# A change to a kernel

A Trainium2 kernel in Tile for eight cores. Each change is traced through the code before it is run; then its result is given, and at the end why.

## The inputs

From the reference program:

~~~python
kernel_name = 'mk_decoder_postln_d1_seqx_r4_1db7b8'
~~~

The reference program's inputs, by name, type and shape, before any split over the cores:

~~~text
x: bfloat16 [8, 512, 256]
ctx_1024: bfloat16 [8, 512, 256]
L0_attn_Wq: bfloat16 [256, 256]
L0_attn_Wkv: bfloat16 [256, 512]
L0_attn_q_g: bfloat16 [16]
L0_attn_q_b: bfloat16 [16]
L0_attn_k_g: bfloat16 [16]
L0_attn_k_b: bfloat16 [16]
L0_attn_Wwin: bfloat16 [256, 32]
L0_attn_bwin: bfloat16 [32]
L0_attn_Wout: bfloat16 [256, 256]
L0_ffn_router_w: bfloat16 [8, 256]
L0_ffn_expert_w1: bfloat16 [8, 1024, 256]
L0_ffn_expert_w2: bfloat16 [8, 256, 1024]
~~~

## The kernel

This version passes the check below.

~~~python
import concourse.bass as bass
import concourse.tile as tile
from concourse import mybir
from concourse.libnrt import PhysicalAddress, get_dma_mask_from_physical, logical_to_physical_core_id
F32 = mybir.dt.float32
BF = mybir.dt.bfloat16
AF = mybir.ActivationFunctionType
OP = mybir.AluOpType
AX = mybir.AxisListType
CORES = ("core_a", "core_b", "hbm")
NW = 17
KB = 48
EPS = 1e-5
def input_shard_spec():
    return {"x": (CORES, None, None), "ctx_1024": (CORES, None, None)}
def kernel(tc, ins, outs):
    nc = tc.nc
    ins = {k: (v[:] if len(v.shape) == 1 else v[:, :] if len(v.shape) == 2 else v[:, :, :]) for k, v in ins.items()}
    x = ins["x"].flatten_outer_dims()
    ctx = ins["ctx_1024"].flatten_outer_dims()
    out = outs[0][:, :, :]
    V, S, G, T, SY = nc.vector, nc.scalar, nc.gpsimd, nc.tensor, nc.sync
    with tc.sbuf_pool(name="cst", bufs=1) as C, \
         tc.sbuf_pool(name="wk", bufs=2) as W, \
         tc.psum_pool(name="ps", bufs=1) as PS, \
         tc.tile_pool(name="dr", bufs=1, space=bass.MemoryType.DRAM) as DR:
        class Banks:
            def __init__(self, banks):
                self.use(banks)
            def use(self, banks):
                self.banks, self.n = banks, 0
            def __call__(self, dt=F32):
                b = self.banks[self.n % len(self.banks)]
                self.n += 1
                return PS.tile([128, 512] if dt == F32 else [128, 1024], dt, tag=f"b{b}", name=f"b{b}")
        ps = Banks(list(range(8)))
        class Pinned:
            def __init__(self, engine):
                self.engine = engine
            def __getattr__(self, name):
                call = getattr(self.engine, name)
                return lambda *a, **k: tc.keep_in_program_order(call(*a, **k))
        V, S, T, SY = Pinned(nc.vector), Pinned(nc.scalar), Pinned(nc.tensor), Pinned(nc.sync)
        xT = C.tile([128, 2, 512], BF, name="xT")
        SY.dma_start(out=xT[:], in_=x[:, :], transpose=True)
        wkv = C.tile([128, 2, 512], BF, name="wkv")
        nc.scalar.dma_start(out=wkv[:], in_=ins["L0_attn_Wkv"].rearrange("(k p) n -> p k n", p=128))
        wwin = C.tile([128, 2, 32], BF, name="wwin")
        nc.scalar.dma_start(out=wwin[:], in_=ins["L0_attn_Wwin"].rearrange("(k p) n -> p k n", p=128))
        bwin = C.tile([1, 32], BF, name="bwin")
        nc.scalar.dma_start(out=bwin[:], in_=ins["L0_attn_bwin"].unsqueeze(0))
        wq = C.tile([128, 2, 256], BF, name="wq")
        SY.dma_start(out=wq[:], in_=ins["L0_attn_Wq"].rearrange("(k p) n -> p k n", p=128))
        gb4 = C.tile([16, 4], BF, name="gb4")
        with nc.allow_non_contiguous_dma(reason="four 16-vectors"):
            for i, nm in enumerate(["k_g", "k_b", "q_g", "q_b"]):
                SY.dma_start(out=gb4[:, i:i + 1], in_=ins["L0_attn_" + nm].unsqueeze(1))
        ident = C.tile([128, 128], BF, name="ident")
        V.memset(ident[:], 1.0)
        G.affine_select(ident[:], ident[:], pattern=[[-1, 128]], compare_op=OP.is_equal, fill=0.0, base=0, channel_multiplier=1)
        every = C.tile([128, 8, 4, 256], BF, name="every")
        flat = every[:].rearrange("p r t n -> p (r t n)")
        vr = flat[:, 0:2176].rearrange("p (b n) -> p b n", b=16)
        z = flat[:, 2176:3328].bitcast(F32).rearrange("p (t w h) -> p t w h", t=4, w=9)
        neg = flat[:, 3328:4096]
        lnc = flat[:, 4096:5120].bitcast(F32)
        rsc = flat[:, 5120:5632]
        ones = C.tile([128, 128], BF, name="ones")
        V.memset(ones[:], 1.0)
        busy = Banks([7])()
        for _ in range(32):
            T.matmul(busy[:, 0:128], ones[:], ones[:], start=True, stop=True)
        V.memset(neg, -1e9)
        bm = C.tile([128, 8, 16], BF, name="bm")
        V.memset(bm[:], 1.0 / 16)
        G.affine_select(bm[:], bm[:], pattern=[[-16, 8], [0, 16]], compare_op=OP.is_ge, fill=0.0, base=0, channel_multiplier=1)
        G.affine_select(bm[:], bm[:], pattern=[[16, 8], [0, 16]], compare_op=OP.is_ge, fill=0.0, base=15, channel_multiplier=-1)
        bmf = bm[:].rearrange("p a b -> p (a b)")
        cm = C.tile([128, 128], BF, name="cm")
        V.tensor_sub(cm[:], ident[:], bmf)
        epsc = C.tile([128, 1], F32, name="epsc")
        V.memset(epsc[:], EPS)
        nhalf = C.tile([128, 1], F32, name="nhalf")
        V.memset(nhalf[:], -0.5)
        rr = C.tile([128, 9], F32, name="rr")
        G.iota(rr[:], pattern=[[1, 9]], base=0, channel_multiplier=0, allow_small_or_imprecise_dtypes=True)
        bmc = C.tile([128, 32], BF, name="bmc")
        V.memset(bmc[:], 0.0)
        V.tensor_copy(bmc[:, 0:8], bm[:, :, 0])
        ex = C.tile([128, 4, 128], BF, name="ex")
        for n in range(4):
            V.tensor_copy(ex[:, n].rearrange("p (a b) -> p a b", a=8), ident[:, 32 * n:32 * n + 8].unsqueeze(2).broadcast_to([128, 8, 16]))
        hm = C.tile([128, 4], F32, name="hm")
        V.tensor_add(hm[:], bm[:, 0:4, 0], bm[:, 4:8, 0])
        V.tensor_scalar(hm[:], hm[:], 16.0, None, OP.mult)
        rep = C.tile([16, 8, 16], BF, name="rep")
        V.tensor_copy(rep[:], ident[0:16, 0:16].unsqueeze(1).broadcast_to([16, 8, 16]))
        zr = C.tile([8, 16, 17], BF, name="zr")
        V.memset(zr[:], 0.0)
        V.memset(zr[:, :, 16], 1.0)
        km = C.tile([128, 2, 4, 528], BF, name="km")
        V.memset(km[:, :, :, 0:8], 0.0)
        V.memset(km[:, :, :, 520:528], 0.0)
        vs = C.tile([128, 4, 2, 8, 17], BF, name="vs")
        V.memset(vs[:, :, :, :, 16], 1.0)
        eb = C.tile([128, 4, 16, 64], BF, name="eb")
        (G.memset(eb[:].rearrange("p a b c -> p (a b c)").bitcast(F32), 0.0))
        tiny = C.tile([128, 1], F32, name="tiny")
        S.activation(tiny[:], ones[:, 0:1], AF.Silu)
        pd = DR.tile([512, KB * 16], BF, name="pd")
        vd = DR.tile([528, 272], BF, name="vd")
        for t in range(4):
            S.dma_start(out=pd[t * 128:(t + 1) * 128, :], in_=neg)
        SY.dma_start(out=vd[0:8, :], in_=zr[:].rearrange("p h d -> p (h d)"))
        SY.dma_start(out=vd[520:528, :], in_=zr[:].rearrange("p h d -> p (h d)"))
        ctxT = C.tile([128, 2, 512], BF, name="ctxT")
        SY.dma_start(out=ctxT[:], in_=ctx[:, :], transpose=True)
        xtok = C.tile([128, 4, 256], BF, name="xtok")
        SY.dma_start(out=xtok[:], in_=x.rearrange("(t p) n -> p t n", p=128))
        ctok = C.tile([128, 4, 256], BF, name="ctok")
        SY.dma_start(out=ctok[:], in_=ctx.rearrange("(t p) n -> p t n", p=128))
        wout = C.tile([128, 2, 256], BF, name="wout")
        SY.dma_start(out=wout[:], in_=ins["L0_attn_Wout"].rearrange("(k p) n -> p k n", p=128))
        rw8 = C.tile([8, 256], BF, name="rw8")
        SY.dma_start(out=rw8[:], in_=ins["L0_ffn_router_w"])
        qn = C.tile([128, 2, 512], BF, name="qn")
        hbuf = C.tile([128, 2, 8, 256], BF, name="hbuf")
        hb2 = hbuf[:].rearrange("p a b c -> p a (b c)")
        cen, tm = [hb2[:, i].rearrange("p (n s) -> p n s", n=4) for i in range(2)]
        sqs = {}
        def project(i, c):
            wt = (wkv, wq)[i]
            p = ps()
            for k in range(2):
                T.matmul(p[:], wt[:, k, c * 128: (c + 1) * 128], xT[:, k, :], start=(k == 0), stop=(k == 1))
            s_ = W.tile([128, 512], BF, tag="silu", name="silu", bufs=4)
            S.activation(s_[:], p[:], AF.Silu)
            return s_
        def center(n, s_):
            pc = ps()
            T.matmul(pc[:], cm[:], s_[:], start=True, stop=True)
            if n < 2:
                V.tensor_copy(cen[:, n], pc[:])
            else:
                S.activation(cen[:, n], pc[:], AF.Copy)
            sq = W.tile([128, 512], BF, tag="sq", name="sq", bufs=4)
            V.tensor_tensor(sq[:], cen[:, n], cen[:, n], OP.mult)
            sqs[n] = sq
        sk = [project(0, c) for c in range(2)]
        pw = ps()
        for t in range(4):
            for k in range(2):
                T.matmul(pw[:, t * 32:(t + 1) * 32], xT[:, k, t * 128:(t + 1) * 128], wwin[:, k, :], start=(k == 0), stop=False)
            T.matmul(pw[:, t * 32:(t + 1) * 32], ones[0:1, :], bwin[:], start=False, stop=True)
        wp = C.tile([128, 4, 32], F32, name="wp")
        S.activation(wp[:], pw[:, 0:128].rearrange("p (t n) -> p t n", t=4), AF.Silu)
        sq_ = [project(1, c) for c in range(2)]
        th = C.tile([128, 4, 32], F32, name="th")
        S.activation(th[:], wp[:], AF.Tanh, scale=0.5)
        center(0, sk[0])
        wid = C.tile([128, 4, 16], F32, name="wid")
        V.tensor_scalar(wid[:], th[:, :, 0:16], 4.0, 4.5, OP.mult, OP.add)
        shp = C.tile([128, 4, 16], F32, name="shp")
        V.tensor_scalar(shp[:], th[:, :, 16:32], 4.75, 5.25, OP.mult, OP.add)
        pen = C.tile([128, 4, NW, 16], BF, name="pen")
        pb = C.tile([128, 4, KB, 16], BF, name="pb")
        def slopes(t):
            zt = z[:, t:t + 2]
            V.tensor_tensor(zt, wid[:, t:t + 2].unsqueeze(2).broadcast_to([128, 2, 9, 16]),
                            rr[:].unsqueeze(1).unsqueeze(3).broadcast_to([128, 2, 9, 16]), OP.subtract)
            V.tensor_tensor(zt, zt, shp[:, t:t + 2].unsqueeze(2).broadcast_to([128, 2, 9, 16]), OP.mult)
        def penalties(t):
            V.tensor_scalar(pen[:, t:t + 2, 8:17], z[:, t:t + 2], -1.0, 5000.0, OP.add, OP.mult)
            V.tensor_copy(pen[:, t:t + 2, 0:8], pen[:, t:t + 2, 16:8:-1])
            for u in (t, t + 1):
                dst = bass.AP(pd.tensor, pd.offset + u * 128 * KB * 16, [[32 * KB * 16, 4], [(KB + 1) * 16, 32], [1, NW * 16]])
                SY.dma_start(out=dst, in_=pen[:, u].rearrange("p w h -> p (w h)"))
        def band(t):
            SY.dma_start(out=pb[:, t:t + 2].rearrange("p t k h -> p t (k h)"), in_=pd[t * 128:(t + 2) * 128, :].rearrange("(t p) n -> p t n", p=128))
        slopes(0)
        center(1, sk[1])
        center(2, sq_[0])
        S.activation(z[:, 0:2], z[:, 0:2], AF.Tanh, scale=0.5)
        center(3, sq_[1])
        penalties(0)
        slopes(2)
        for t in range(0, 4, 2):
            p = ps()
            for j in range(2):
                for k in range(2):
                    T.matmul(p[:, j * 256:(j + 1) * 256], xT[:, k, (t + j) * 128:(t + j + 1) * 128], wkv[:, k, 256:512], start=(k == 0), stop=(k == 1))
            for j in range(2):
                S.activation(vs[:, t + j, :, :, 0:16].rearrange("p i j d -> p j i d"),
                             p[:, j * 256:(j + 1) * 256].rearrange("p (j i d) -> p j i d", j=8, i=2), AF.Silu)
        SY.dma_start(out=vd[8:520, :].rearrange("(t p) n -> p t n", p=128), in_=vs[:].rearrange("p t i j d -> p t (i j d)"))
        band(0)
        for i in range(2):
            vsrc = bass.AP(vd.tensor, vd.offset + 136 * i, [[272, KB], [32 * 272, 16], [1, 136]])
            SY.dma_start(out=vr[64 * i:64 * i + KB], in_=vsrc)
        gbf = C.tile([128, 4], F32, name="gbf")
        pg = ps()
        T.matmul(pg[:, 0:4], rep[:].rearrange("p a b -> p (a b)"), gb4[:], start=True, stop=True)
        V.tensor_scalar(gbf[:, 2:4], pg[:, 2:4], 0.25, None, OP.mult)
        V.tensor_copy(gbf[:, 0:2], pg[:, 0:2])
        bh = C.tile([128, 4], F32, name="bh")
        V.tensor_scalar(bh[:], hm[:], gbf[:, 1:2], None, OP.mult)
        pv = ps()
        for n in range(4):
            T.matmul(pv[32 * n:32 * n + 32, :], bmc[:], sqs[n][:], start=True, stop=True)
        S.activation(lnc, pv[:], AF.Ln, bias=epsc[:])
        def ranged(lo, hi, banks):
            w = hi - lo
            ps = Banks(banks)
            S.activation(rsc[:, lo:hi], lnc[:, lo:hi], AF.Exp, scale=-0.5)
            for c in range(2):
                pr = ps()
                for i in range(2):
                    n = 2 * i + c
                    T.matmul(pr[:, i * w:(i + 1) * w], ex[:, n, :], rsc[:, lo:hi], start=True, stop=True)
                for i in range(2):
                    n = 2 * i + c
                    V.scalar_tensor_tensor(tm[:, n, lo:hi], pr[:, i * w:(i + 1) * w], gbf[:, 2 * i:2 * i + 1], cen[:, n, lo:hi], OP.mult, OP.mult)
                for v in (2, 3, 0, 1):
                    if v == 2 or (v == 1 and lo == 0):
                        S.activation(km[:, c, v, 8 + lo:8 + hi], tm[:, c, lo:hi], AF.Identity, bias=bh[:, v:v + 1], scale=hm[:, v:v + 1])
                    else:
                        (G if v == 3 else V).tensor_scalar(km[:, c, v, 8 + lo:8 + hi], tm[:, c, lo:hi], gbf[:, 1:2], hm[:, v:v + 1], OP.add, OP.mult)
                V.tensor_scalar(qn[:, c, lo:hi], tm[:, 2 + c, lo:hi], gbf[:, 3:4], None, OP.add)
        ranged(0, 144, [5, 6])
        S.activation(z[:, 2:4], z[:, 2:4], AF.Tanh, scale=0.5)
        penalties(2)
        band(2)
        V, S, T, SY = nc.vector, nc.scalar, nc.tensor, nc.sync
        w1T = C.tile([128, 8, 2, 1024], BF, name="w1T")
        w2T = C.tile([128, 8, 8, 256], BF, name="w2T")
        for e in range(8):
            for dst, nm in ((w1T, "w1"), (w2T, "w2")):
                d = SY.dma_start(out=dst[:, e], in_=ins["L0_ffn_expert_" + nm][e], transpose=True)
                tc.keep_in_program_order(d)
        cneg = C.tile([128, 128], BF, name="cneg")
        G.memset(cneg[:], 0.0)
        G.affine_select(cneg[:], cneg[:], pattern=[[-1, 128]], compare_op=OP.is_ge, fill=-1e10, base=0, channel_multiplier=1)
        rw = C.tile([128, 2, 8], F32, name="rw")
        rwm = C.tile([8, 1], F32, name="rwm")
        V.tensor_reduce(rwm[:], rw8[:], AX.X, OP.add)
        V.tensor_scalar(rwm[:], rwm[:], 1.0 / 256, None, OP.mult)
        rwc = C.tile([8, 256], F32, name="rwc")
        V.tensor_scalar(rwc[:], rw8[:], rwm[:], None, OP.subtract)
        identf = C.tile([128, 128], F32, name="identf")
        G.tensor_copy(identf[:], ident[:])
        prw = ps()
        for k in range(2):
            T.transpose(prw[:, k * 8:(k + 1) * 8], rwc[:, k * 128:(k + 1) * 128], identf[0:8, 0:8])
        V.tensor_copy(rw[:], prw[:, 0:16].rearrange("p (k e) -> p k e", k=2))
        mean = C.tile([128, 128], BF, name="mean")
        G.memset(mean[:], 1.0 / 256)
        pm = ps()
        for k in range(2):
            T.matmul(pm[:], mean[:], ctxT[:, k, :], start=(k == 0), stop=(k == 1))
        for k in range(2):
            V.tensor_tensor(ctxT[:, k], ctxT[:, k], pm[:], OP.subtract)
        tri = C.tile([128, 128], BF, name="tri")
        G.memset(tri[:], 1.0)
        G.affine_select(tri[:], tri[:], pattern=[[1, 128]], compare_op=OP.is_ge, fill=0.0, base=0, channel_multiplier=-1)
        io = C.tile([128, 256], BF, name="io")
        G.iota(io[:], pattern=[[1, 256]], base=1, channel_multiplier=0, allow_small_or_imprecise_dtypes=True)
        tw = C.tile([128, 4, 8, 2], BF, name="tw")
        for j in range(2):
            G.iota(tw[:, j::2, :, 0], pattern=[[0, 2], [0, 8]], base=128 * j + 1, channel_multiplier=1, allow_small_or_imprecise_dtypes=True)
        Mk = C.tile([128, 4, 8], BF, name="Mk")
        x2h = C.tile([128, 4, 256], BF, name="x2h")
        x2l = C.tile([128, 4, 256], BF, name="x2l")
        ybuf = C.tile([128, 2, 2, 256], BF, name="ybuf")
        yT = C.tile([128, 2, 2, 256], BF, name="yT")
        G.memset(yT[:].rearrange("p a b c -> p (a b c)").bitcast(F32), 0.0)
        G.memset(ybuf[:].rearrange("p a b c -> p (a b c)").bitcast(F32), 0.0)
        mine = C.tile([128, 4, 256], BF, name="mine")
        def ln_stats(src):
            st = W.tile([128, 6], F32, tag="bst", name="bst", bufs=4)
            mv = W.tile([128, 2], F32, tag="bmv", name="bmv", bufs=4)
            V.bn_stats(st[:], src)
            V.bn_aggr(mv[:], st[:])
            r = W.tile([128, 1], F32, tag="r2", name="r2", bufs=4)
            V.tensor_scalar(r[:], mv[:, 1:2], EPS, None, OP.add)
            G.tensor_tensor(r[:], r[:], nhalf[:], OP.pow)
            return mv, r
        def norm(dst, src, mv, r, eng=V):
            eng.tensor_scalar(dst, src, mv[:, 0:1], r[:], OP.subtract, OP.mult)
        def transpose2(ps, dst, src, dt=BF):
            p = ps(dt=dt)
            for k in range(2):
                T.transpose(p[:, k * 128:(k + 1) * 128], src[:, k * 128:(k + 1) * 128], (ident if dt == BF else identf)[:])
            S.activation(dst, p[:, 0:256].rearrange("p (k n) -> p k n", k=2), AF.Copy)
        under_way = []
        busy = Banks([7])()
        def warm(*srcs):
            for src in srcs:
                T.matmul(busy[:, 0:src.shape[-1]], ident[:], src, start=True, stop=True)
        def attn(t):
            ps = Banks([2 * t, 2 * t + 1] if t < 2 else [4, 5]) if t < 3 else Banks([6, 5])
            E = eb[:, t].rearrange("p (c g j) k -> p g c j k", c=2, g=2)
            pbt = pb[:, t].rearrange("p k (c g j) -> p g c j k", c=2, g=2)
            mx = W.tile([128, 2, 8], BF, tag="mx", name="mx", bufs=4)
            scs = []
            for g in range(2):
                sc = ps()
                scs.append(sc)
                T.matmul(sc[:, 0:384].rearrange("p (c j k) -> p c j k", c=2, j=4), ident[:], pbt[:, g], start=True, stop=True)
                for c in range(2):
                    for b in range(4):
                        o = t * 128 + b * 32
                        T.matmul(sc[b * 32:(b + 1) * 32, c * 192:(c + 1) * 192].rearrange("p (j k) -> p j k", j=4),
                                 qn[64 * g:64 * g + 64, c, o:o + 32], km[64 * g:64 * g + 64, c, :, o:o + KB],
                                 start=False, stop=True, skip_group_check=True)
            for g in range(2):
                s3 = scs[g][:, 0:384].rearrange("p (h k) -> p h k", k=KB)
                V.tensor_reduce(mx[:, g], s3, AX.X, OP.max, negate=True)
                T.matmul(scs[g][:, 0:384], ident[:], mx[:, g].unsqueeze(2).broadcast_to([128, 8, KB]),
                         start=False, stop=True, skip_group_check=True)
                for c in range(2):
                    S.activation(E[:, g, c, :, 0:KB], scs[g][:, c * 192:(c + 1) * 192].rearrange("p (j k) -> p j k", j=4), AF.Exp)
                yield
            E = eb[:, t]
            pt = ps(dt=BF)
            at = W.tile([128, 8, 128], BF, tag="at", name="at", bufs=3)
            for u in range(2):
                for j in range(4 * u, 4 * u + 4):
                    T.transpose(pt[:, j * 128:(j + 1) * 128], E[:, 2 * j:2 * j + 2, :].rearrange("p a k -> p (a k)"), ident[:])
            for u in range(2):
                S.activation(at[:, 4 * u:4 * u + 4], pt[:, u * 512:u * 512 + 512].rearrange("p (j n) -> p j n", j=4), AF.Copy)
            warm(*[E[:, 8 * u:8 * u + 8, :].rearrange("p a k -> p (a k)") for u in range(2)])
            yield
            pos = [ps(), ps()]
            for j in range(8):
                for i in range(2):
                    for b in range(4):
                        T.matmul(pos[i][b * 32:(b + 1) * 32, j * 17:(j + 1) * 17], at[64 * i:64 * i + KB, j, b * 32:(b + 1) * 32],
                                 vr[64 * i:64 * i + KB, 4 * t + b, j * 17:(j + 1) * 17], start=True, stop=True)
            yield
            warm(at[:, 0:4].rearrange("p j n -> p (j n)"))
            ri = W.tile([128, 2, 8], F32, tag="ri", name="ri", bufs=4)
            ob = W.tile([128, 8, 2, 16], BF, tag="ob", name="ob", bufs=4)
            for i in range(2):
                po3 = pos[i][:, 0:136].rearrange("p (h d) -> p h d", d=17)
                V.reciprocal(ri[:, i], po3[:, :, 16])
                V.tensor_tensor(ob[:, :, i], po3[:, :, 0:16], ri[:, i].unsqueeze(2).broadcast_to([128, 8, 16]), OP.mult)
            yield
            oT = W.tile([128, 2, 128], BF, tag="oT", name="oT", bufs=4)
            transpose2(ps, oT[:], ob[:].rearrange("p j i d -> p (j i d)"))
            pz = ps()
            for c in range(2):
                T.matmul(pz[:, 0:256], oT[:, c, :], wout[:, c, :], start=(c == 0), stop=(c == 1))
            yield
            tz = W.tile([128, 256], F32, tag="tz", name="tz", bufs=2)
            S.activation(tz, pz[:, 0:256], AF.Tanh, scale=0.5)
            V.scalar_tensor_tensor(tz, tz, 1.0, pz[:, 0:256], OP.add, OP.mult)
            y1 = W.tile([128, 256], F32, tag="y1", name="y1", bufs=3)
            V.scalar_tensor_tensor(y1[:], tz, 0.5, xtok[:, t, :], OP.mult, OP.add)
            yield
            y1b = W.tile([128, 256], BF, tag="y1b", name="y1b", bufs=4)
            S.activation(y1b[:], y1[:], AF.Copy)
            y1T = W.tile([128, 2, 128], BF, tag="y1T", name="y1T", bufs=4)
            transpose2(ps, y1T[:], y1b[:])
            warm(y1b[:], y1b[:])
            mv, r = ln_stats(y1[:])
            yield
            n = (t + 1) * 128
            pq = ps()
            for k in range(2):
                T.matmul(pq[:, 0:n], y1T[:, k, :], ctxT[:, k, 0:n], start=(k == 0), stop=False)
            T.matmul(pq[:, n - 128:n], ident[:], cneg[:], start=False, stop=True)
            warm(y1T[:].rearrange("p k n -> p (k n)"))
            ss = W.tile([128, 1], F32, tag="ss", name="ss", bufs=4)
            m = W.tile([128, 1], F32, tag="m", name="m", bufs=4)
            V.tensor_reduce(m[:], pq[:, 0:n], AX.X, OP.max, negate=True)
            r16 = W.tile([128, 1], F32, tag="r16", name="r16", bufs=4)
            V.tensor_scalar(r16[:], r[:], 1.0 / 16, None, OP.mult)
            V.tensor_tensor(m[:], m[:], r16[:], OP.mult)
            yield
            P = W.tile([128, 512], BF, tag="P", name="P", bufs=3)
            S.activation(P[:, 0:n], pq[:, 0:n], AF.Exp, bias=m[:], scale=r16[:], accum_out=ss[:])
            x1 = W.tile([128, 256], F32, tag="x1", name="x1", bufs=4)
            nb = W.tile([128, 1], F32, tag="nb", name="nb", bufs=4)
            V.scalar_tensor_tensor(nb[:], mv[:, 0:1], -1.0, r[:], OP.mult, OP.mult)
            S.activation(x1[:], y1[:], AF.Identity, bias=nb[:], scale=r[:])
            yield
            pt = ps(dt=BF)
            for i in range(t + 1):
                T.transpose(pt[:, i * 128:(i + 1) * 128], P[:, i * 128:(i + 1) * 128], ident[:])
            PT = W.tile([128, 512], BF, tag="PT", name="PT", bufs=2)
            S.activation(PT[:, 0:n], pt[:, 0:n], AF.Copy)
            warm(P[:, 0:n])
            def keep_hot(n):
                if t in (1, 2) or t == 3 and not len(passed) < 4 and not under_way:
                    warm(*[PT[:, 0:256]] * n)
            passed.add(t)
            if len(passed) == 4:
                S.activation(W.tile([128, 1], BF, tag="gl", name="gl")[:], PT[:, n - 1:n], AF.Gelu)
            pa = ps()
            for i in range(t + 1):
                T.matmul(pa[:, 0:256], PT[:, i * 128:(i + 1) * 128], ctok[:, i, :], start=(i == 0), stop=(i == t))
            keep_hot(5)
            yield
            y2 = W.tile([128, 256], F32, tag="y2", name="y2", bufs=2)
            V.reciprocal(ss[:], ss[:])
            V.scalar_tensor_tensor(y2[:], pa[:, 0:256], ss[:], x1[:], OP.mult, OP.add)
            yield
            y2T = W.tile([128, 2, 128], F32, tag="y2T", name="y2T", bufs=2)
            transpose2(ps, y2T[:], y2[:], F32)
            mv, r = ln_stats(y2[:])
            yield
            keep_hot(4)
            pr_ = ps()
            for k in range(2):
                T.matmul(pr_[:, 0:8], y2T[:, k, :], rw[:, k, :], start=(k == 0), stop=(k == 1))
            keep_hot(4)
            rs_ = W.tile([128, 8], F32, tag="rs_", name="rs_", bufs=4)
            V.tensor_copy(rs_[:], pr_[:, 0:8])
            m8 = W.tile([128, 8], F32, tag="m8", name="m8", bufs=4)
            V.max(m8[:], rs_[:])
            V.tensor_scalar(Mk[:, t], rs_[:], m8[:, 1:2], None, OP.is_ge)
            routed.add(t)
            dd = W.tile([128, 1], F32, tag="dd", name="dd", bufs=4)
            V.tensor_sub(dd[:], m8[:, 1:2], m8[:, 0:1])
            V.tensor_tensor(dd[:], dd[:], r[:], OP.mult)
            x2 = W.tile([128, 256], F32, tag="x2", name="x2", bufs=3)
            nb = W.tile([128, 1], F32, tag="nb2", name="nb2", bufs=2)
            V.scalar_tensor_tensor(nb[:], mv[:, 0:1], -1.0, r[:], OP.mult, OP.mult)
            S.activation(x2h[:, t], y2[:], AF.Identity, bias=nb[:], scale=r[:])
            if t < 2:
                norm(x2[:], y2[:], mv, r)
            else:
                S.activation(x2[:], y2[:], AF.Identity, bias=nb[:], scale=r[:])
            G.tensor_tensor(x2l[:, t], x2[:], x2h[:, t], OP.subtract)
            S.activation(dd[:], dd[:], AF.Tanh, scale=0.5)
            yield
            e1 = W.tile([128, 8], F32, tag="e1", name="e1", bufs=4)
            E = V if t == 1 else G
            E.tensor_scalar(e1[:], rs_[:], m8[:, 0:1], None, OP.is_equal)
            wb = W.tile([128, 1], F32, tag="wb", name="wb", bufs=4)
            E.tensor_scalar(wb[:], dd[:], 0.5, 0.5, OP.mult, OP.add)
            E.tensor_scalar(e1[:], e1[:], dd[:], None, OP.mult)
            if t == 1:
                V.scalar_tensor_tensor(tw[:, t, :, 1], Mk[:, t], wb[:], e1[:], OP.mult, OP.subtract)
            else:
                mw = W.tile([128, 8], F32, tag="mw", name="mw", bufs=2)
                G.tensor_scalar(mw[:], Mk[:, t], wb[:], None, OP.mult)
                G.tensor_tensor(tw[:, t, :, 1], mw[:], e1[:], OP.subtract)
            weighed.add(t)
            yield
        I32 = mybir.dt.int32
        ET = mybir.EngineType
        shc = C.tile([1, 4], I32, name="shc")
        for i, c in enumerate((1, 2, 128, 256)):
            G.memset(shc[:, i:i + 1], c)
        eps = Banks([0, 1, 2])
        Rs, pouts, xss, PTs = {}, {}, {}, {}
        def lists(h):
            t0, ps = 2 * h, eps
            pr = ps()
            for j in range(2):
                T.matmul(pr[0:1, 16:24], ones[:, 0:1], Mk[:, t0 + j], start=(j == 0), stop=(j == 1))
            for j in range(2):
                T.matmul(pr[:, j * 8:(j + 1) * 8], tri[:], Mk[:, t0 + j], start=True, stop=(j == 0))
                if j:
                    T.matmul(pr[:, 8:16], ones[:], Mk[:, t0], start=False, stop=True)
            cf = W.tile([1, 16], F32, tag="cf", name="cf")
            V.tensor_scalar(cf[:, 8:16], pr[0:1, 16:24], 128.0, 127.0, OP.is_gt, OP.mult)
            ci = W.tile([1, 20], I32, tag="ci", name="ci")
            V.tensor_copy(ci[:, 16:20], shc[:])
            V.tensor_scalar(ci[:, 0:8], pr[0:1, 16:24], 1.0, None, OP.max)
            V.tensor_scalar(ci[:, 8:16], cf[:, 8:16], 1.0, None, OP.add)
            R = W.tile([128, 2, 8], F32, tag="R", name="R", bufs=2)
            V.tensor_tensor(R[:], pr[:, 0:16].rearrange("p (t e) -> p t e", t=2), Mk[:, t0:t0 + 2], OP.mult)
            Rs[h] = R
            yield
            _, cnt = nc.values_load_multi_w_load_instructions(ci[:, :], engines=(ET.PE, ET.Activation, ET.DVE), min_val=1, max_val=256,
                                                              skip_runtime_bounds_check_because="the counts are clamped to 1..256")
            one, two, c128, c256 = cnt[16:20]
            for e in range(0, 8, 4):
                T.move_shape([T.shape_register(16 * h + e + i) for i in range(4)], [[(one, cnt[e + i])] for i in range(4)])
            if h:
                yield
            for e in range(0, 8, 4):
                V.move_shape([V.shape_register(8 * h + e + i) for i in range(4)], [[(one, cnt[e + i]), (c256, two)] for i in range(4)])
                S.move_shape([S.shape_register(16 * h + e + i) for i in range(4)], [[(one, cnt[e + i]), (c256, two)] for i in range(4)])
            if h:
                yield
            for e in range(0, 8, 4):
                T.move_shape([T.shape_register(16 * h + 8 + e + i) for i in range(4)], [[(one, cnt[8 + e + i])] for i in range(4)])
                S.move_shape([S.shape_register(16 * h + 8 + e + i) for i in range(4)], [[(one, cnt[8 + e + i]), (c128, two)] for i in range(4)])
            yield
        def accumulator(h):
            t0 = 2 * h
            pout = Banks([3 + 4 * h])()
            pouts[h] = pout[:].rearrange("p (t n) -> p t n", t=2)
            for i, part in enumerate((x2h, x2l)):
                tc.keep_in_program_order(T.matmul(pout[:], ident[:], part[:, t0:t0 + 2].rearrange("p t n -> p (t n)"), start=(i == 0), stop=True,
                                                  skip_group_check=i > 0))
        def experts():
            ps = eps
            fetched = []
            def dispatch(i):
                h, e = divmod(i, 8)
                rn = T.shape_register(16 * h + e)
                P = W.tile([128, 2, 256], BF, tag="Pe", name="Pe", bufs=3)
                for j in range(2):
                    V.tensor_scalar(P[:, j, :], io[:], Rs[h][:, j, e:e + 1], None, OP.is_equal)
                px = ps()
                for k in range(2):
                    for j in range(2):
                        T.matmul(px[:, k * 256:(k + 1) * 256].shape_from_register(rn), x2h[:, 2 * h + j, k * 128:(k + 1) * 128],
                                 P[:, j, :].shape_from_register(rn), start=(j == 0), stop=(j == 1))
                xs = W.tile([128, 2, 256], BF, tag="xs", name="xs", bufs=3)
                rv = V.shape_register(8 * h + e)
                c = V.tensor_copy(xs[:].shape_from_register(rv), px[:].rearrange("p (k n) -> p k n", k=2).shape_from_register(rv))
                fetched.append(c)
                pi = ps()
                for c in range(2):
                    for j in range(2):
                        T.matmul(pi[:, 2 * c:2 * c + 2], P[:, j, c * 128:(c + 1) * 128], tw[:, 2 * h + j, e, :], start=(j == 0), stop=(j == 1))
                inf = W.tile([128, 4], F32, tag="inf", name="inf", bufs=3)
                V.tensor_copy(inf[:], pi[:, 0:4])
                PT = W.tile([128, 2, 256], BF, tag="PT8", name="PT8", bufs=5)
                for c in range(2):
                    (G if c and h and i not in (11, 12) else V).tensor_scalar(PT[:, c], io[:], inf[:, 2 * c:2 * c + 1], inf[:, 2 * c + 1:2 * c + 2], OP.is_equal, OP.mult)
                xss[i], PTs[i] = xs, PT
            def up(i):
                h, e = divmod(i, 8)
                rn, ra, hb, xs = T.shape_register(16 * h + e), S.shape_register(16 * h + e), hbuf[:, e % 2], xss[i]
                for f in range(0, 8, 2):
                    p = ps()
                    for g in range(2):
                        for k in range(2):
                            T.matmul(p[:, g * 256:(g + 1) * 256].shape_from_register(rn), w1T[:, e, k, (f + g) * 128:(f + g + 1) * 128],
                                     xs[:, k, :].shape_from_register(rn), start=(k == 0), stop=(k == 1))
                    S.activation(hb[:, f:f + 2, :].shape_from_register(ra), p[:].rearrange("p (g n) -> p g n", g=2).shape_from_register(ra), AF.Gelu)
            def down(i):
                h, e = divmod(i, 8)
                rn, ra, hb, yt = T.shape_register(16 * h + e), S.shape_register(16 * h + e), hbuf[:, e % 2], yT[:, e % 2]
                py = ps()
                for k in range(2):
                    for f in range(8):
                        T.matmul(py[:, k * 256:(k + 1) * 256].shape_from_register(rn), w2T[:, e, f, k * 128:(k + 1) * 128],
                                 hb[:, f, :].shape_from_register(rn), start=(f == 0), stop=(f == 7))
                S.activation(yt[:].shape_from_register(ra), py[:].rearrange("p (k n) -> p k n", k=2).shape_from_register(ra), AF.Copy)
            def turn(i):
                h, e = divmod(i, 8)
                rt, rc, rv, yt, yb = (T.shape_register(16 * h + 8 + e), S.shape_register(16 * h + 8 + e),
                                      V.shape_register(8 * h + e), yT[:, e % 2], ybuf[:, e % 2])
                pt = ps()
                py = pt[:, 0:128].bitcast(BF)
                for k in range(2):
                    T.transpose(py[:, k * 128:(k + 1) * 128], yt[:, k, 0:128], ident[:])
                p1 = pt[:, 256:512]
                for k in range(2):
                    T.matmul(p1[:, k * 128:(k + 1) * 128].shape_from_register(rt), yt[:, k, 128:256], ident[:].shape_from_register(rt), start=True, stop=True)
                V.tensor_copy(yb[:, 0], py)
                S.activation(yb[:, 1].rearrange("p (k n) -> p k n", k=2).shape_from_register(rc),
                             p1.rearrange("p (k n) -> p k n", k=2).shape_from_register(rc), AF.Copy)
            def combine(i):
                h, e = divmod(i, 8)
                rc, yb, PT = T.shape_register(16 * h + 8 + e), ybuf[:, e % 2], PTs[i]
                for j in range(2):
                    T.matmul(pouts[h][:, j], PT[:, 0, j * 128:(j + 1) * 128], yb[:, 0], start=False, stop=True, skip_group_check=True)
                for j in range(2):
                    for k in range(2):
                        T.matmul(pouts[h][:, j, k * 128:(k + 1) * 128].shape_from_register(rc), PT[:, 1, j * 128:(j + 1) * 128],
                                 yb[:, 1, k * 128:(k + 1) * 128].shape_from_register(rc), start=False, stop=True, skip_group_check=True)
            def finish_(h):
                st = W.tile([128, 2, 6], F32, tag="fst", name="fst", bufs=2)
                mv = W.tile([128, 2, 2], F32, tag="fmv", name="fmv", bufs=2)
                r = W.tile([128, 2], F32, tag="fr", name="fr", bufs=2)
                nb = W.tile([128, 1], F32, tag="fnb", name="fnb", bufs=2)
                for j in range(2):
                    V.bn_stats(st[:, j], pouts[h][:, j])
                for j in range(2):
                    V.bn_aggr(mv[:, j], st[:, j])
                V.tensor_scalar(r[:], mv[:, :, 1], EPS, None, OP.add)
                G.tensor_tensor(r[:], r[:], nhalf[:].broadcast_to([128, 2]), OP.pow)
                last = W.tile([128, 256], F32, tag="last", name="last", bufs=1)
                S.activation(last[:], pouts[h][:, 1], AF.Copy)
                yield
                yield
                V.scalar_tensor_tensor(nb[:], mv[:, 1, 0:1], -1.0, r[:, 1:2], OP.mult, OP.mult)
                pin = tc.keep_in_program_order
                pin(S.activation(mine[:, 2 * h + 1, :], last[:], AF.Identity, bias=nb[:], scale=r[:, 1:2]))
                pin(V.tensor_scalar(mine[:, 2 * h, :], pouts[h][:, 0], mv[:, 0, 0:1], r[:, 0:1], OP.subtract, OP.mult))
                yield
            with tc.high_priority():
                dispatch(0)
            with tc.issue_after(fetched[0].ins):
                dispatch(1)
            with tc.high_priority():
                up(0)
            yield
            under_way.append(1)
            pre, end = None, None
            for i in range(16):
                if {2, 3} <= ready and len(ps.banks) == 3:
                    ps.banks = [0, 1, 2, 4, 5, 6]
                if i + 2 < 16:
                    with tc.issue_after(fetched[i].ins):
                        dispatch(i + 2)
                    yield
                if i + 1 < 16:
                    up(i + 1)
                    yield
                if i > 1:
                    if i in (2, 10):
                        accumulator(i // 8)
                    combine(i - 2)
                    yield
                if i:
                    turn(i - 1)
                    yield
                down(i)
                yield
                if pre is None and i >= 2:
                    while not {2, 3} <= ready:
                        yield
                    pre = lists(1)
                    next(pre)
                elif pre is not None:
                    next(pre, None)
                if i == 3:
                    tc.keep_in_program_order(nc.vector.memset(every[0:1, 0, 0, 0:1], 0.0))
                if i == 9:
                    end = finish_(0)
                if end is not None:
                    next(end, None)
            combine(14)
            turn(15)
            yield
            combine(15)
            yield
            yield from finish_(1)
        def run(gens):
            live = list(gens)
            while live:
                for g in list(live):
                    if next(g, "end") == "end":
                        live.remove(g)
        def delayed(g, n):
            for _ in range(n):
                yield
            yield from g
        ready, passed, routed, weighed = set(), set(), set(), set()
        def tile_(t):
            yield from attn(t)
            ready.add(t)
        def moe():
            while not {0, 1} <= routed:
                yield
            yield from lists(0)
            while not ({0, 1} <= weighed and len(passed) == 4):
                yield
            yield from experts()
        def ranges():
            for i, (lo, hi) in enumerate(((144, 328), (328, 512))):
                ranged(lo, hi, [2 + 2 * i, 3 + 2 * i])
                yield
            G.memset(hbuf[:].rearrange("p a b c -> p (a b c)").bitcast(F32), 0.0)
        m = moe()
        run([tile_(0), ranges(), delayed(tile_(1), 1), m, delayed(tile_(2), 3), m, delayed(tile_(3), 4), m])
        CH = [list(range(8))]
        ENG = [mybir.EngineType.SP, mybir.EngineType.Activation, mybir.EngineType.Pool]
        pid = nc.partition_id(engines=ENG)
        with tc.collective(replica_groups=CH, shared_outs=[every[:]], sems=5) as cc:
            for h in range(2):
                inc = [0] * 4
                for arm in tc.SwitchCoreId([mybir.EngineType.Pool], n=128):
                    r = arm.logical % 8
                    dst = logical_to_physical_core_id(arm.logical - r, arm.node_id_4, trn_type="TRN2")
                    mask = get_dma_mask_from_physical(arm.pa.phys, dst)
                    to = PhysicalAddress.from_phys(dst)
                    cc.remote_dma(every[:, r, 2 * h:2 * h + 2], mine[:, 2 * h:2 * h + 2, :], remote_sem=cc.sems[h * (1 + r // 2)],
                                  pid=to.pnc, routing_id=to.rid, dma_engine_mask=mask)
                    inc[r // 2] += bin(mask).count("1") if arm.logical < 8 else 0
                o = out.rearrange("r (t p) n -> p r t n", p=128)
                with tc.If(pid == 0):
                    if h == 0:
                        cc.wait_inc(cc.sems[0], sum(inc), acquire=[every[:, :, 0:2]])
                        for t in range(2):
                            SY.dma_start(out=o[:, :, t], in_=every[:, :, t, :])
                    else:
                        for q in range(4):
                            cc.wait_inc(cc.sems[1 + q], inc[q], acquire=[every[:, 2 * q:2 * q + 2, 2:4]])
                            for t in range(2, 4):
                                (SY, S)[q % 2].dma_start(out=o[:, 2 * q:2 * q + 2, t], in_=every[:, 2 * q:2 * q + 2, t, :])
~~~

## The check

Each version is built for the chip and then run in the instruction-level simulator with its race detector on. The run must end, and the outputs must be finite and agree with the reference within bounds. A version can fail by a data race, a semaphore race, a deadlock, NaN or inf, wrong values, a read of memory that it has not written, or a refusal by the build. The simulator fills memory that was never written with NaN and refuses most reads of bytes that still belong to an earlier tile. Tile gives a tile its slot at its first write; tiles of one tag take their slots in the order in which the code first writes them, while other ready work may be reordered; a deadlock over slots is found when the kernel is built.

## Change 1, to the kernel above

~~~diff
--- before.py
+++ after.py
@@ -662,7 +662,7 @@
                 yield
             G.memset(hbuf[:].rearrange("p a b c -> p (a b c)").bitcast(F32), 0.0)
         m = moe()
-        run([tile_(0), ranges(), delayed(tile_(1), 1), m, delayed(tile_(2), 3), m, delayed(tile_(3), 4), m])
+        run([tile_(0), delayed(ranges(), 1), delayed(tile_(1), 1), m, delayed(tile_(2), 4), m, delayed(tile_(3), 5), m])
         CH = [list(range(8))]
         ENG = [mybir.EngineType.SP, mybir.EngineType.Activation, mybir.EngineType.Pool]
         pid = nc.partition_id(engines=ENG)
~~~

### Trace

1. The diff has one hunk, the `run([...])` line. `ranges()` becomes `delayed(ranges(), 1)`, `tile_(2)` goes from delay 3 to 4, and `tile_(3)` from 4 to 5. `tile_(0)`, `tile_(1)` and the three `m` entries stay. Trace order moves for the `km`/`qn` writes, banks 2-5, the `hbuf` memset and the rotating `W` tags. No shape, semaphore or tile size moves.

2. Rounds by hand. `delayed` yields n times, so `ranges` idles in round 1, runs `ranged(144, 328)` in round 2 and `ranged(328, 512)` in round 3, and does the `hbuf` memset in round 4. Tile 0 starts in round 1, tile 1 in round 2, tile 2 in round 5 (was 4) and tile 3 in round 6 (was 5).

3. Does any tile read `km` or `qn` before it is written? Scores read `km[..., o:o + KB]` with `o = t * 128 + b * 32`.
   - Tile 0 reaches 96+48 = 144; `ranged(0, 144, [5, 6])` wrote 8..152 and 0..8 is zeroed.
   - Tile 1 reaches 272 and `qn` 256. It starts in round 2, but `ranges` stands before it in the list, so `km` up to 336 and `qn` up to 328 are already traced.
   - Tile 2 (to 400) and tile 3 (to 528) come after round 3, which writes to 520; 520:528 was memset to 0.

   This was the tightest place, and list order closes it.

4. PSUM banks. `ranged(lo, hi, [2 + 2 * i, 3 + 2 * i])` takes 2,3 in round 2, just before tile 1's first tiles on 2,3. Its `pr` tiles are read only inside that call. Banks 4,5 are taken in round 3, before tile 2 in round 5. Tiles 2 and 3 share bank 5, and their offset is still one round, so their mutual sequence on it is the old one.

5. `hbuf` holds `cen` and `tm`. The memset follows the last `ranged` in the same generator, and `up(0)` comes far later. Tile tracks these accesses on one tile, so the move from round 3 to 4 breaks nothing.

6. Step numbers in `attn`: `passed` at 11, `routed` at 14, `weighed` at 15, end at 16. Tile 1 is routed in round 15 and weighed in round 16. Tile 2 now passes in round 15 and tile 3 in round 16 (were 14 and 15).
   - `lists(0)` takes the first two `m` calls of round 15, then `m` polls.
   - In round 16 the third `m` call sees all four passed and starts `experts`. Tile 2 has then done step 12 and tile 3 step 11, the same state as before the change.
   - Afterwards `experts` is one call further ahead of tiles 2 and 3.

7. Can that lead hurt? Until both are ready, `eps` uses banks 0,1,2 and `accumulator(0)` bank 3; tiles 2 and 3 use 4,5,6 and `warm` uses 7. `experts` needs 13 calls to the yield after `down(2)`: one in round 16 and twelve in rounds 17-20. Tile 3 ends in round 21, so `while not {2, 3} <= ready` polls and the third call proceeds. `lists(1)`, the wider bank list, the `every` memset at `i == 3` and bank 7 at `i == 10` thus all stay after tiles 2 and 3.

8. Could a rotating tag make a tile wait on a later access? `bmv`/`r2` with 4 slots are now ordered t0a, t1a, t2a, t0b, t3a, t1b, t2b, t3b.
   - t3a (round 13) needs t0a, last used in round 10.
   - t1b (14) needs t1a (11), and t2b (17) needs t2a (14).
   - t3b (18) needs t0b, last used in round 14.

   All of these point backward.

9. Other tags:
   - `PT` with 2 slots: tile 3 in round 16 needs tile 1's, whose last `keep_hot` is in round 15.
   - `y2`: tile 2 in round 16 needs tile 0's, done in 14.
   - `y1` with 3: tile 3 in round 12 needs tile 0's, done in 10.
   - `at`: round 8 against 5.
   - `P`: round 15 against 11.

   The later starts leave more room.

10. `keep_hot` for t=3: at step 11 `under_way` is still empty and `passed` is full, so its `warm` runs; at step 14 `under_way` is set and it is skipped. `busy` gets no access after `accumulator(1)` takes bank 7. The `gl` activation still runs in tile 3.

11. Weighing up: no operand, size or semaphore is altered, and each moved write still precedes its readers in trace order. The riskiest access is tile 1's read of `km` up to 272 in the very round that writes it, closed by `delayed(ranges(), 1)` standing before `delayed(tile_(1), 1)`. What remains is the scheduler's reordering of ready work. A pass is expected.

Verdict before the run: it passes the check (chance of passing: 91 in 100).

### Result

The version passed the check.

## Why change 1 passed

A near version deadlocked:

~~~text
concourse.bass_interp.DeadlockException: Deadlock detected!
Tile b5_1259 (needed by I-1260, InstMatmult from kernel.py::292) is waiting for a slot of tag 'b5' (without tag= or offset=, a tile's tag is its name) of pool 'ps' (bufs=1); all of that tag's slots are held by b5_1198.
Tile PT_1203 (needed by I-1204, InstActivation from kernel.py::391) is waiting for a slot of tag 'PT' (without tag= or offset=, a tile's tag is its name) of pool 'wk' (bufs=2); all of that tag's slots are held by PT_1104, PT_1157.
If the tiles on a line above must be live at the same time, raise bufs= for their tag or give some of them another tag.
[cut]
~~~

From that version to this one:

~~~diff
--- before.py
+++ after.py
@@ -663,5 +663,5 @@
             G.memset(hbuf[:].rearrange("p a b c -> p (a b c)").bitcast(F32), 0.0)
         m = moe()
-        run([tile_(0), delayed(ranges(), 1), delayed(tile_(1), 2), m, delayed(tile_(2), 3), m, delayed(tile_(3), 4), m])
+        run([tile_(0), delayed(ranges(), 1), delayed(tile_(1), 1), m, delayed(tile_(2), 4), m, delayed(tile_(3), 5), m])
         CH = [list(range(8))]
         ENG = [mybir.EngineType.SP, mybir.EngineType.Activation, mybir.EngineType.Pool]
~~~

The near version broke at the two slots of tag `PT`, and this version keeps clear of that fault. Tile 3's `PT` takes the slot of tile 1's, and the last reader of tile 1's is its second `keep_hot(4)`, in step 14 of `attn`. With `delayed(tile_(1), 1)` and `delayed(tile_(3), 5)`, that reader is traced in round 15 and tile 3's `PT` in round 16, so the wait points backward.

The near version had delays 2, 3 and 4 for tiles 1, 2 and 3. Tile 3 reached step 11 in round 15, one round before tile 1's step 14 in round 16. By that order `PT_1203` is tile 3's, and `PT_1104` and `PT_1157` are those of tiles 1 and 2.

The cycle likely closes through `busy`. Tile 3's `keep_hot(5)` reads `PT_1203` and writes `busy` before tile 1's `keep_hot(4)` writes it, yet that later warm must finish before `PT_1104` is freed. The message names no `busy` access.

`b5_1198` is then tile 3's `pt`, held until `PT` copies it out, and `b5_1259` is likely tile 2's `transpose2` in step 13.

The rule comes from the message and the stated check: a slot is freed only after its holder's last access, and one tag's tiles take slots in code order.

On a chip. No chip run of this version is shown, and a pass in the simulator leaves that open.

The trace in hindsight. The forecast was right. Step 9 decided it: "tile 3 in round 16 needs tile 1's, whose last `keep_hot` is in round 15" recounts exactly. Step 3's "This was the tightest place" and step 11's choice of the `km` read as riskiest stand by the count: one delay less for tile 1 would trace that read before its write, while one delay less for tile 3 would still leave its `PT` after tile 1's last reader. The near version keeps `ranges` ahead of tile 1 and broke elsewhere, at tile 3's `PT` slot, which step 9 counted without calling it close. The rounds, the `bmv`/`r2` order in step 8, the 13 calls in step 7 and the remaining tag rounds all recount. No step rested on left-out lines. The pass settles step 11's doubt about the scheduler's reordering for this simulated build.

To carry over. When staggered generators share a tag with fewer slots than generators, recount after each delay change whether the last reader of the slot's old tile is traced before the new tile's first write. Include late readers such as warm-up matmuls that also write one shared tile.
